# A change to a kernel

A Trainium2 kernel in raw Bass. Each change is traced through the code before it is run; then its result is given, and at the end why.

## The inputs

From the reference program:

~~~python
kernel_name = 'mk_flamingo_gated_d1_seqx_r4_bbd7c3'
~~~

The reference program's inputs, by name, type and shape:

~~~text
x: float32 [8, 256, 256]
ctx_1024: float32 [8, 120, 256]
g_xattn: float32 [1]
g_ffn: float32 [1]
L0_xattn_Wq: float32 [256, 256]
L0_xattn_bq: float32 [256]
L0_xattn_Wk: float32 [256, 256]
L0_xattn_bk: float32 [256]
L0_xattn_Wv: float32 [256, 256]
L0_xattn_bv: float32 [256]
L0_ffn_router_w: float32 [8, 256]
L0_ffn_gate_w: float32 [8, 704, 256]
L0_ffn_up_w: float32 [8, 704, 256]
L0_ffn_down_w: float32 [8, 256, 704]
~~~

## The kernel

This version passes the check below. Parts that the changes do not touch are left out, as marked.

~~~python
from contextlib import ExitStack
import concourse.bass as bass
from concourse import mybir
F32 = mybir.dt.float32
F32R = mybir.dt.float32r
BF16 = mybir.dt.bfloat16
I32 = mybir.dt.int32
U32 = mybir.dt.uint32
ALU = mybir.AluOpType
ACT = mybir.ActivationFunctionType
AX_X = mybir.AxisListType.X
P = 128
B, S, H = 8, 256, 256
K = 120
N = B * S
E, I = 8, 704
C = H // P
TB = S // P
NTOK = N // P
NT = (N + E - 1 + E * (P - 1)) // P
HALF = I // 2
CI = (I + P - 1) // P
LAST = I - (CI - 1) * P
RING = 4
GU = C * 4 * HALF
SPLIT = 3
RAW = 2
SURE = N // P
EPS = 1e-5
MAGIC = 0x5F3759DF
NORM = H ** -0.5
def flamingo_moe(nc, x, ctxT, g_x, g_f, WqT, WkT, Wv, bv, WrT, Wgu, Wd, WdL, out):
    with ExitStack() as stack:
        def sb(name, shape, dt=F32):
            return stack.enter_context(nc.sbuf_tensor(name, shape, dt))
        def sem(name):
            return stack.enter_context(nc.semaphore(name))
        rows = nc.dram_tensor("x1_rows", (N + 1, H), F32, kind="Internal").ap()
        raw_gu = sb("raw_gu", [P, RAW, GU])
        raw_d = sb("raw_d", [P, CI, H])
        wgu = sb("wgu", [P, SPLIT, 2, C, 4, HALF], F32R)
        wd = sb("wd", [P, SPLIT, 2, CI, H], F32R)
        xhT = sb("xhT", [P, 2, 2, C, P], F32R)
        hT = sb("hT", [P, 2, CI, P], F32R)
        ctx_sb = sb("ctx_sb", [P, C, B * K])
        wqT = sb("wqT", [P, C, H + 1])
        wkT = sb("wkT", [P, C, H + 1])
        wv = sb("wv", [P, C, H])
        wrT = sb("wrT", [P, C, E])
        bvb = sb("bvb", [P, H])
        gates = sb("gates", [P, 2])
        tg = sb("tg", [P, 2])
        tgn = sb("tgn", [P, 1])
        bvt = bvb
        wrc = sb("wrc", [P, C, E])
        ident = sb("ident", [P, P])
        ones_row = sb("ones_row", [1, P])
        tri = sb("tri", [P, P], BF16)
        ones_b = sb("ones_b", [P, P], BF16)
        iota_p = sb("iota_p", [P, 1])
        iota_lo = sb("iota_lo", [P, P], BF16)
        iota_hi = sb("iota_hi", [P, 1, NT])
        iota_t = sb("iota_t", [P, NTOK, 1])
        iota_e = sb("iota_e", [P, 1, E])
        starts = sb("starts", [P, NT, 1])
        MT = sb("MT", [P, C, H + 1])
        wqbk = sb("wqbk", [P, C + 1])
        A = sb("A", [P, C, B * K])
        brow = sb("brow", [P, B * K])
        V = sb("V", [P, B, H])
# ... lines 71 to 83 left out
        x1 = sb("x1", [P, 2, TB, H])
        st2 = sb("st2", [P, NTOK, 6])
        mv2 = sb("mv2", [P, NTOK, 2])
        rs2 = sb("rs2", [P, 2, NTOK])
        x1T = wkT[:, :, 0:H]
        pick = sb("pick", [P, NTOK])
        oh = sb("oh", [P, NTOK, E], BF16)
        cnt = sb("cnt", [P, 5, E])
        cnt_i = sb("cnt_i", [P, 2, E], I32)
        slot = sb("slot", [P, NTOK])
        slot_i = sb("slot_i", [P, 3, NTOK], I32)
        used = sb("used", [P, 1], I32)
        turn = sb("turn", [P, NT], I32)
        r3 = sb("r3", [P, NTOK, 3, 2], BF16)
        stat = sb("stat", [P, 2, NT])
        table = sb("table", [P, NT], I32)
        expert = sb("expert", [P, NT], I32)
        free_x = xin[:].rearrange("p t h -> p (t h)")
        free_a = A[:].rearrange("p c n -> p (c n)")
        def part(room, start, *dims):
            size = 1
            for d in dims:
                size *= d
            names = " ".join("abc"[:len(dims)])
            view = room[:, start:start + size]
            if len(dims) > 1:
                view = view.rearrange(f"p ({names}) -> p {names}", **dict(zip("abc", dims)))
            return view, start + size
        free_c = ctx_sb[:].rearrange("p c n -> p (c n)")
        ohhi, at = part(free_c, 0, NTOK, NT)
        ohlo, _ = part(free_c[:, at:at + NTOK * P // 2].bitcast(BF16), 0, NTOK, P)
        at += NTOK * P // 2
        uv, _ = part(free_c[:, at:at + NTOK * NT].bitcast(BF16), 0, NTOK, 2, NT)
        rsel, _ = part(V[:].rearrange("p b h -> p (b h)")[:, 0:NTOK * 3 * NT].bitcast(BF16), 0, NTOK, 6, NT)
        mean_w = V[:, B - 1, 0:P]
        free_m = MT[:].rearrange("p c n -> p (c n)")
        top8, at = part(free_m, 0, NTOK, 8)
        idx8, _ = part(free_m[:, at:at + NTOK * 8].bitcast(U32), 0, NTOK, 8)
        free_q = wqT[:].rearrange("p c n -> p (c n)")
        past, at = part(free_q, 0, NT, E)
        rk, at = part(free_q, at, NTOK, E)
        xg, at = part(free_x, 0, RING, H)
        og, at = part(free_x, at, RING, H)
        xh, at = part(free_x, at, 2, H)
        sg, at = part(free_x, at, I)
        hm, at = part(free_a, 0, I)
        slot_f, at = part(free_a, at, 2, NTOK)
        tabf, at = part(free_a, at, NT)
        tab2, at = part(free_a, at, NT)
        exf, at = part(free_a, at, NT)
        trf, at = part(free_a, at, 2, NT)
        rem, at = part(free_a, at, 2, NTOK, 2)
        ps = stack.enter_context(nc.psum_tensor("ps", [P, 8, 512], F32))
        d_x = [sem(f"d_x{i}") for i in range(B)]
        d_wv, d_wq, d_ctx, d_sm, d_g = sem("d_wv"), sem("d_wq"), sem("d_ctx"), sem("d_sm"), sem("d_g")
        d_w = [sem(f"d_w{e}") for e in range(E)]
        w_ready = sem("w_ready")
        a_hg, a_hd = sem("a_hg"), sem("a_hd")
        p_lg, p_ld = sem("p_lg"), sem("p_ld")
        k_pool = sem("k_pool")
        a_tg, v_tg = sem("a_tg"), sem("v_tg")
        t_mt, a_mt = sem("t_mt"), sem("a_mt")
        t_v, v_v = sem("t_v"), sem("v_v")
        t_a, a_a = sem("t_a"), sem("a_a")
        t_br, a_br = sem("t_br"), sem("a_br")
        v_chain = sem("v_chain")
        v_st1 = sem("v_st1")
        a_xn, t_t1, a_xnT = sem("a_xn"), sem("t_t1"), sem("a_xnT")
        t_s, v_max, a_exp = sem("t_s"), sem("v_max"), sem("a_exp")
        t_t2, a_pT, t_pv = sem("t_t2"), sem("a_pT"), sem("t_pv")
        v_x1, v_aggr = sem("v_x1"), sem("v_aggr")
        d_row = [sem("d_row0"), sem("d_row1")]
        d_zrow = sem("d_zrow")
        t_t3, a_x1T = sem("t_t3"), sem("a_x1T")
        t_wr, v_wrc = sem("t_wr"), sem("v_wrc")
        v_rsel, t_stat, v_stat = sem("v_rsel"), sem("t_stat"), sem("v_stat")
        v_sort = sem("v_sort")
        t_lg, v_oh = sem("t_lg"), sem("v_oh")
        t_rk, v_lo, t_tab, v_tab, v_exp = sem("t_rk"), sem("v_lo"), sem("t_tab"), sem("v_tab"), sem("v_exp")
        d_gath = [sem(f"d_gath{r}") for r in range(RING)]
        d_scat = [sem(f"d_scat{r}") for r in range(RING)]
        a_xh, t_tx, a_xhT, v_xhT = sem("a_xh"), sem("t_tx"), sem("a_xhT"), sem("v_xhT")
        t_gu, a_sg, v_h = sem("t_gu"), sem("a_sg"), sem("v_h")
        t_th, a_hT, v_hT = sem("t_th"), sem("a_hT"), sem("v_hT")
        t_y, v_out = sem("t_y"), sem("v_out")
        idle = {n: sem(f"idle_{n}") for n in ("pe", "act", "dve", "pool", "sp")}
        def after(eng, name, s, value):
            if isinstance(value, int):
                if value > 0:
                    eng.wait_ge(s, value)
            else:
                eng.wait_ge(s, value)
                eng.sem_inc(idle[name], 1)
        def every_tile(eng, name, tile, drain):
            for j in range(7):
                tile(j // 4 - 1 if j < 3 else 0, j + 1 if j < 3 else j - 3, first=(j == 0))
            with eng.Fori(1, (SURE - 3) // 4, 1) as m:
                for q in range(4):
                    tile(m, q)
            for j in range(3 + 4 * ((SURE - 3) // 4), SURE):
                tile((j - 3) // 4, (j - 3) % 4)
            n_used = eng.value_load(used[0:1, 0:1], min_val=SURE, max_val=NT)
            for j in range(SURE, NT + 1):
                if j < NT:
                    with eng.If(n_used > j):
                        tile((j - 3) // 4, (j - 3) % 4, ahead1=(j + 1 < NT), ahead2=(j + 2 < NT))
                        eng.sem_inc(idle[name], 1)
                with eng.If(n_used == j):
                    drain((j - 4) // 4, (j - 4) % 4)
        block = stack.enter_context(nc.Block())
        @block.sync
        def _(sp):
            def ap(t, c):
                return t.rearrange("(c p) n -> p c n", c=c)
            sp.dma_start(wkT[:], ap(WkT, C)).then_inc(d_wq, 16)
            sp.dma_start(wqT[:], ap(WqT, C)).then_inc(d_wq, 16)
            sp.dma_start(ctx_sb[:], ap(ctxT, C)).then_inc(d_ctx, 16)
            xv = x.rearrange("b (t p) h -> b p t h", p=P)
            for b in range(B):
                if b == 2:
                    sp.dma_start(wv[:], ap(Wv, C)).then_inc(d_wv, 16)
                sp.dma_start(xin[:, TB * b:TB * b + TB, :], xv[b]).then_inc(d_x[b], 16)
            def load_gu(e):
                if e >= RAW:
                    sp.wait_ge(a_hg, e - RAW + 1)
                    sp.wait_ge(p_lg, e - RAW + 1)
                sp.dma_start(raw_gu[:, e % RAW], Wgu[e]).then_inc(d_w[e], 16)
            def load_d(e):
                if e:
                    sp.wait_ge(a_hd, e)
                    sp.wait_ge(p_ld, e)
                sp.dma_start(raw_d[:, 0:CI - 1].rearrange("p c n -> p (c n)"), Wd[e]).then_inc(d_w[e], 16)
                sp.dma_start(raw_d[0:LAST, CI - 1, :], WdL[e]).then_inc(d_w[e], 16)
            load_gu(0)
            load_d(0)
            load_gu(1)
            for e in range(E):
                if e:
                    load_d(e)
                sp.wait_ge(d_w[e], 48)
                sp.sem_inc(w_ready, 1)
                if e + 2 < E:
                    load_gu(e + 2)
        @block.gpsimd
        def _(pool):
            kinds = [
                lambda: pool.memset(ident[:], 0.0),
                lambda: pool.memset(tri[:], 1.0),
                lambda: pool.memset(ones_b[:], 1.0),
                lambda: pool.memset(ones_row[:], 1.0),
                lambda: pool.memset(mean_w, 1.0 / H),
            ]
            for make in kinds:
                make().then_inc(k_pool, 1)
            fl = dict(allow_small_or_imprecise_dtypes=True)
            pool.wait_ge(k_pool, 5)
            pool.affine_select(out=ident[:], in_=ident[:], compare_op=ALU.not_equal, fill=1.0, base=0,
                               pattern=[[-1, P]], channel_multiplier=1).then_inc(k_pool, 1)
            pool.affine_select(out=tri[:], in_=tri[:], compare_op=ALU.is_gt, fill=0.0, base=0,
                               pattern=[[1, P]], channel_multiplier=-1).then_inc(k_pool, 1)
            pool.iota(iota_p[:], pattern=[[0, 1]], base=0, channel_multiplier=1, **fl).then_inc(k_pool, 1)
            pool.iota(iota_lo[:], pattern=[[1, P]], base=0, channel_multiplier=0, **fl).then_inc(k_pool, 1)
            pool.iota(iota_e[:].rearrange("p a b -> p (a b)"), pattern=[[1, E]], base=0, channel_multiplier=0, **fl).then_inc(k_pool, 1)
            pool.iota(iota_hi[:].rearrange("p a b -> p (a b)"), pattern=[[1, NT]], base=0, channel_multiplier=0, **fl).then_inc(k_pool, 1)
            pool.iota(iota_t[:].rearrange("p a b -> p (a b)"), pattern=[[1, NTOK]], base=-NTOK, channel_multiplier=0, **fl).then_inc(k_pool, 1)
            pool.iota(starts[:].rearrange("p a b -> p (a b)"), pattern=[[P, NT]], base=0, channel_multiplier=0, **fl).then_inc(k_pool, 1)
            def low_gu(slot, raw):
                for c in range(C):
                    hi = wgu[:, slot, 0, c].rearrange("p o g n -> p (o g n)").bitcast(F32)
                    lo = wgu[:, slot, 1, c].rearrange("p o g n -> p (o g n)")
                    src = raw_gu[:, raw, GU // C * c:GU // C * (c + 1)].rearrange("p o n -> p (o n)")
                    ins = pool.tensor_tensor(lo, src, hi, ALU.subtract)
                ins.then_inc(p_lg, 1)
            def low_d(slot):
                pool.tensor_tensor(wd[:, slot, 1, 0:CI - 1, :].rearrange("p o c n -> p (o c n)"),
                                   raw_d[:, 0:CI - 1, :].rearrange("p c n -> p (c n)"),
                                   wd[:, slot, 0, 0:CI - 1, :].rearrange("p o c n -> p (o c n)").bitcast(F32),
                                   ALU.subtract)
                pool.tensor_tensor(wd[0:LAST, slot, 1, CI - 1, :].rearrange("p o n -> p (o n)"),
                                   raw_d[0:LAST, CI - 1, :],
                                   wd[0:LAST, slot, 0, CI - 1, :].rearrange("p o n -> p (o n)").bitcast(F32),
                                   ALU.subtract).then_inc(p_ld, 1)
            for e in range(SPLIT):
                pool.wait_ge(a_hg, e + 1)
                low_gu(slice(e, e + 1), slice(e % RAW, e % RAW + 1))
                pool.wait_ge(a_hd, e + 1)
                low_d(slice(e, e + 1))
            for par in range(2):
                pool.wait_ge(d_row[par], 16 * (B // 2))
            pool.wait_ge(d_zrow, 16)
            pool.wait_ge(v_tab, 1)
            def gather(j):
                pool.indirect_dma_start(
                    out=xg[:, j % RING, :], out_offset=None, in_=rows,
                    in_offset=bass.IndirectOffsetOnAxis(ap=table[:, j:j + 1], axis=0)).then_inc(d_gath[j % RING], 16)
            def scatter(j):
                pool.indirect_dma_start(
                    out=out, out_offset=bass.IndirectOffsetOnAxis(ap=table[:, j:j + 1], axis=0),
                    in_=og[:, j % RING, :], in_offset=None, bounds_check=N - 1,
                    oob_is_err=False).then_inc(d_scat[j % RING], 16)
            def tile(j):
                if 1 < j:
                    now = pool.value_load(turn[0:1, j - 1:j], min_val=0, max_val=1)
                    with pool.If(now > 0):
                        e = pool.value_load(expert[0:1, j - 2:j - 1], min_val=0, max_val=E - 1 - SPLIT)
                        after(pool, "pool", a_hd, e + SPLIT + 1)
                        low_d(bass.ds(e % SPLIT, 1))
                if 0 < j < NT - 1:
                    now = pool.value_load(turn[0:1, j:j + 1], min_val=0, max_val=1)
                    with pool.If(now > 0):
                        e = pool.value_load(expert[0:1, j - 1:j], min_val=0, max_val=E - 1 - SPLIT)
                        after(pool, "pool", a_hg, e + SPLIT + 1)
                        low_gu(bass.ds(e % SPLIT, 1), bass.ds((e + SPLIT) % RAW, 1))
                pool.wait_ge(v_out, j + 1)
                if j + RING < NT:
                    gather(j + RING)
                scatter(j)
            for j in range(RING):
                gather(j)
            for j in range(SURE):
                tile(j)
            n_used = pool.value_load(used[0:1, 0:1], min_val=SURE, max_val=NT)
            for j in range(SURE, NT + 1):
                if j < NT:
                    with pool.If(n_used > j):
                        tile(j)
                with pool.If(n_used == j):
                    for r in range(RING):
                        pool.wait_ge(d_scat[r], 16 * len(range(r, j, RING)))
                    pool.sem_inc(idle["pool"], 1)
        @block.scalar
        def _(act):
            rv = rows[0:N].rearrange("(b t p) h -> b p t h", p=P, t=TB)
            act.dma_start(gates[:, 0:1], g_x.to_broadcast([P, 1])).then_inc(d_g, 16)
            act.dma_start(gates[:, 1:2], g_f.to_broadcast([P, 1])).then_inc(d_g, 16)
            act.dma_start(bvb[:], bv.to_broadcast([P, H])).then_inc(d_sm, 16)
            act.dma_start(wrT[:], WrT.rearrange("(c p) n -> p c n", c=C)).then_inc(d_sm, 16)
            act.wait_ge(d_g, 32)
            act.activation(tg[:], gates[:], ACT.Tanh).then_inc(a_tg, 1)
            act.wait_ge(t_mt, 1)
            for m in range(C):
                act.activation(MT[:, m, :], ps[:, 4 + m, 0:H + 1], ACT.Copy).then_inc(a_mt, 1)
            act.activation(wqbk[:, 0:C], ps[:, 4, 300:300 + C], ACT.Copy, scale=-1.0).then_inc(a_mt, 1)
            act.activation(wqbk[0:1, C:C + 1], ps[0:1, 5, 300:301], ACT.Copy, scale=-1.0).then_inc(a_mt, 1)
            def norm1(i):
                act.wait_ge(v_st1, 1 if i < 2 else 2)
                if i:
                    act.wait_ge(t_t1, i)
                for k in range(TB):
                    t = TB * i + k
                    ins = act.activation(xn[:, k, :], xin[:, t, :], ACT.Identity,
                                         scale=rs1[:, t:t + 1], bias=nm1[:, t:t + 1])
                ins.then_inc(a_xn, 1)
            def turned1(i):
                act.wait_ge(t_t1, i + 1)
                if i:
                    act.wait_ge(t_s, i)
                act.activation(xnT[:].rearrange("p c s -> p (c s)"), ps[:, 0, :], ACT.Copy).then_inc(a_xnT, 1)
            def exps(i):
                act.wait_ge(v_max, i + 1)
                if i:
                    act.wait_ge(t_t2, i)
                for k in range(TB):
                    t = TB * i + k
                    ins = act.activation(prob[:, k, :], ps[:, 2, K * k:K * k + K], ACT.Exp, scale=-1.0,
                                         bias=negmax[:, t:t + 1], accum_out=ssum[:, t:t + 1])
                ins.then_inc(a_exp, 1)
            def turned2(i):
                act.wait_ge(t_t2, i + 1)
                if i:
                    act.wait_ge(t_pv, i)
                act.activation(pT[:], ps[0:K, 3, 0:S], ACT.Copy).then_inc(a_pT, 1)
            def turned3(i):
                act.wait_ge(t_t3, i + 1)
                if i:
                    act.wait_ge(t_lg, i)
                act.activation(x1T, ps[:, 1, :].rearrange("p (c s) -> p c s", c=C), ACT.Copy).then_inc(a_x1T, 1)
            def high(src, dst):
                return act.activation(dst, src, ACT.Copy)
            def high_gu(slot, raw, c):
                return high(raw_gu[:, raw, GU // C * c:GU // C * (c + 1)].rearrange("p o n -> p (o n)"),
                            wgu[:, slot, 0, c].rearrange("p o g n -> p (o g n)"))
            def high_d(slot):
                high(raw_d[:, 0:CI - 1, :].rearrange("p c n -> p (c n)"),
                     wd[:, slot, 0, 0:CI - 1, :].rearrange("p o c n -> p (o c n)"))
                high(raw_d[0:LAST, CI - 1, :], wd[0:LAST, slot, 0, CI - 1, :].rearrange("p o n -> p (o n)")).then_inc(a_hd, 1)
            norm1(0)
            act.wait_ge(a_mt, C + 2)
            for q in range(4):
                n, m = q // 2, q % 2
                act.wait_ge(t_a, q + 1)
                act.activation(A[:, m, 480 * n:480 * n + 480], ps[:, q, 0:480], ACT.Identity, scale=-1.0,
                               bias=wqbk[:, m:m + 1]).then_inc(a_a, 1)
            for n in range(2):
                act.wait_ge(t_br, n + 1)
                act.activation(brow[0:1, 480 * n:480 * n + 480], ps[0:1, 6 + n, 0:480], ACT.Identity, scale=-1.0,
                               bias=wqbk[0:1, C:C + 1]).then_inc(a_br, 1)
            turned1(0)
            norm1(1)
            for i in range(B):
                exps(i)
                if i + 1 < B:
                    turned1(i + 1)
                if i:
                    act.wait_ge(v_x1, i)
                    act.dma_start(rv[i - 1], x1[:, (i - 1) % 2]).then_inc(d_row[(i - 1) % 2], 16)
                    turned3(i - 1)
                turned2(i)
                if i + 2 < B:
                    norm1(i + 2)
                if i // 2 < SPLIT:
                    act.wait_ge(w_ready, i // 2 + 1)
                    if i % 2:
                        high_d(slice(i // 2, i // 2 + 1))
                    else:
                        slot, raw = slice(i // 2, i // 2 + 1), slice(i // 2 % RAW, i // 2 % RAW + 1)
                        high_gu(slot, raw, 0)
                        high_gu(slot, raw, 1).then_inc(a_hg, 1)
            act.wait_ge(v_x1, B)
            act.dma_start(rv[B - 1], x1[:, (B - 1) % 2]).then_inc(d_row[(B - 1) % 2], 16)
            act.dma_start(rows[N:N + 1, :], x1[0:1, (B - 1) % 2, 0, :]).then_inc(d_zrow, 16)
            turned3(B - 1)
            def gathered(m, q):
                j = 4 * m + 3 + q
                r = (3 + q) % RING
                after(act, "act", d_gath[r], 16 * (m + (3 + q) // RING + 1))
                after(act, "act", t_tx, j - 1)
                act.activation(xh[:, (3 + q) % 2, :], xg[:, r, 0:H], ACT.Identity,
                               scale=stat[:, 0, bass.ds(j, 1)], bias=stat[:, 1, bass.ds(j, 1)]).then_inc(a_xh, 1)
            def turned_x(m, q):
                j = 4 * m + 3 + q
                after(act, "act", t_tx, j + 1)
                after(act, "act", t_gu, 4 * (j - 1))
                act.activation(xhT[:, (3 + q) % 2, 0].rearrange("p c t -> p (c t)"), ps[:, 7, 0:H],
                               ACT.Copy).then_inc(a_xhT, 1)
            def turned_h(m, q):
                j = 4 * m + 3 + q
                after(act, "act", t_th, j + 1)
                after(act, "act", t_y, j)
                act.activation(hT[:, 0, 0:4, :].rearrange("p c t -> p (c t)"), ps[:, 4, :], ACT.Copy).then_inc(a_hT, 1)
                act.activation(hT[:, 0, 4, :], ps[:, 5, 0:P], ACT.Copy)
                act.activation(hT[0:LAST, 0, 5, :], ps[0:LAST, 5, P:2 * P], ACT.Copy).then_inc(a_hT, 1)
            def silu(m, q, half):
                j = 4 * m + 3 + q
                after(act, "act", t_gu, 4 * j + 2 * half + 1)
                after(act, "act", v_h, 2 * (j - 1) + half + 1)
                act.activation(sg[:, HALF * half:HALF * half + HALF], ps[:, 2 * half, 0:HALF],
                               ACT.Silu).then_inc(a_sg, 1)
            def silus_and_split(m, q):
                j = 4 * m + 3 + q
                now = act.value_load(turn[0:1, bass.ds(j, 1)], min_val=0, max_val=1)
                with act.If(now > 0):
                    e = act.value_load(expert[0:1, bass.ds(j - 1, 1)], min_val=0, max_val=E - 1 - SPLIT)
                    after(act, "act", w_ready, e + SPLIT + 1)
                    slot, raw = bass.ds(e % SPLIT, 1), bass.ds((e + SPLIT) % RAW, 1)
                    silu(m, q, 0)
                    high_gu(slot, raw, 0)
                    silu(m, q, 1)
                    high_gu(slot, raw, 1).then_inc(a_hg, 1)
                    after(act, "act", t_y, j)
                    high_d(slot)
                with act.Else():
                    silu(m, q, 0)
                    silu(m, q, 1)
                act.sem_inc(idle["act"], 1)
            def tile(m, q, first=False, ahead1=True, ahead2=True):
                if not first:
                    turned_h(m, q - 1)
                if ahead1:
                    turned_x(m, q + 1)
                if ahead2:
                    gathered(m, q + 2)
                if ahead1 and not first:
                    silus_and_split(m, q)
                else:
                    silu(m, q, 0)
                    silu(m, q, 1)
            act.wait_ge(v_stat, 1)
            gathered(-1, 1)
            turned_x(-1, 1)
            gathered(-1, 2)
            every_tile(act, "act", tile, turned_h)
        @block.tensor
        def _(pe):
            pe.wait_ge(d_wq, 32)
            for m in range(C):
                for c in range(C):
                    pe.matmul(ps[:, 4 + m, 0:H + 1], wkT[:, c, P * m:P * m + P], wqT[:, c, :],
                              start=(c == 0), stop=(c == C - 1))
            for m in range(C):
                for c in range(C):
                    pe.matmul(ps[:, 4, 300 + m:301 + m], wqT[:, c, P * m:P * m + P], wkT[:, c, H:H + 1],
                              start=(c == 0), stop=(c == C - 1))
            for c in range(C):
                last = pe.matmul(ps[0:1, 5, 300:301], wqT[:, c, H:H + 1], wkT[:, c, H:H + 1],
                                 start=(c == 0), stop=(c == C - 1))
            last.then_inc(t_mt, 1)
            pe.wait_ge(d_ctx, 16)
            pe.wait_ge(a_mt, C + 2)
            for q in range(4):
                n, m = q // 2, q % 2
# ... lines 485 to 498 left out
            def turn1(i):
                pe.wait_ge(a_xn, i + 1)
                if i:
                    pe.wait_ge(a_xnT, i)
                for k in range(TB):
                    for c in range(C):
                        last = pe.transpose(ps[:, 0, S * c + P * k:S * c + P * k + P],
                                            xn[:, k, P * c:P * c + P], ident[:])
                last.then_inc(t_t1, 1)
            def context(i):
                if i:
                    pe.wait_ge(v_v, i)
                for c in range(C):
                    last = pe.matmul(ps[0:K, 6, 0:H], ctx_sb[:, c, K * i:K * i + K], wv[:, c, :],
                                     start=(c == 0), stop=(c == C - 1))
                last.then_inc(t_v, 1)
            def scores(i):
                pe.wait_ge(a_xnT, i + 1)
                if i:
                    pe.wait_ge(a_exp, i)
                for k in range(TB):
                    for c in range(C):
                        pe.matmul(ps[:, 2, K * k:K * k + K], xnT[:, c, P * k:P * k + P],
                                  A[:, c, K * i:K * i + K], start=(c == 0), stop=False)
                    last = pe.matmul(ps[:, 2, K * k:K * k + K], ones_row[:], brow[0:1, K * i:K * i + K],
                                     start=False, stop=True)
                last.then_inc(t_s, 1)
            def turn2(i):
                pe.wait_ge(a_exp, i + 1)
                if i:
                    pe.wait_ge(a_pT, i)
                for k in range(TB):
                    last = pe.transpose(ps[0:K, 3, P * k:P * k + P], prob[:, k, :], ident[:])
                last.then_inc(t_t2, 1)
            def values(i):
                pe.wait_ge(a_pT, i + 1)
                pe.wait_ge(v_v, i + 1)
                if i:
                    pe.wait_ge(v_x1, i)
                for k in range(TB):
                    last = pe.matmul(ps[:, 4, H * k:H * k + H], pT[:, P * k:P * k + P], V[0:K, i, :],
                                     start=True, stop=True)
                last.then_inc(t_pv, 1)
            def turn3(i):
                pe.wait_ge(v_x1, i + 1)
                if i:
                    pe.wait_ge(a_x1T, i)
                for k in range(TB):
                    for c in range(C):
                        last = pe.transpose(ps[:, 1, S * c + P * k:S * c + P * k + P],
                                            x1[:, i % 2, k, P * c:P * c + P], ident[:])
                last.then_inc(t_t3, 1)
            def logits(i):
                pe.wait_ge(a_x1T, i + 1)
                pe.wait_ge(v_wrc, 1)
                if i:
                    pe.wait_ge(v_oh, i)
                for k in range(TB):
                    for c in range(C):
                        last = pe.matmul(ps[:, 5, E * k:E * k + E], x1T[:, c, P * k:P * k + P], wrc[:, c, :],
                                         start=(c == 0), stop=(c == C - 1))
                last.then_inc(t_lg, 1)
# ... lines 561 to 599 left out
            def turn_x(m, q):
                j = 4 * m + 3 + q
                after(pe, "pe", a_xh, j + 1)
                after(pe, "pe", v_xhT, j)
                for c in range(C):
                    last = pe.transpose(ps[:, 7, P * c:P * c + P], xh[:, (3 + q) % 2, P * c:P * c + P], ident[:])
                last.then_inc(t_tx, 1)
            def turn_h(m, q):
                j = 4 * m + 3 + q
                after(pe, "pe", v_h, 2 * (j + 1))
                after(pe, "pe", v_hT, j)
                for c in range(CI):
                    rows_ = P if c < CI - 1 else LAST
                    last = pe.transpose(ps[0:rows_, 4 + c // 4, P * (c % 4):P * (c % 4) + P],
                                        hm[:, P * c:P * c + rows_], ident[:])
                last.then_inc(t_th, 1)
            PASSES = [(0, 0), (0, 1), (1, 0)]
            def up(m, q):
                j = 4 * m + 3 + q
                e = pe.value_load(expert[0:1, bass.ds(j, 1)], min_val=0, max_val=E - 1)
                after(pe, "pe", p_lg, e + 1)
                after(pe, "pe", v_xhT, j + 1)
                slot = bass.ds(e % SPLIT, 1)
                for g in range(4):
                    for c in range(C):
# ... lines 625 to 630 left out
            def down(m, q):
                j = 4 * m + 3 + q
                e = pe.value_load(expert[0:1, bass.ds(j, 1)], min_val=0, max_val=E - 1)
                after(pe, "pe", p_ld, e + 1)
                after(pe, "pe", v_hT, j + 1)
                after(pe, "pe", v_out, j)
                slot = bass.ds(e % SPLIT, 1)
                for c in range(CI):
                    rows_ = P if c < CI - 1 else LAST
                    for x_part, w_part in PASSES:
                        last = pe.matmul(ps[:, 6, 0:H], hT[0:rows_, x_part, c, :],
                                         wd[0:rows_, slot, w_part, c, :].rearrange("p o n -> p (o n)"),
                                         start=(c == 0 and (x_part, w_part) == (0, 0)),
                                         stop=(c == CI - 1 and (x_part, w_part) == PASSES[-1]))
                last.then_inc(t_y, 1)
            def tile(m, q, first=False, ahead1=True, ahead2=True):
                if not first:
                    turn_h(m, q - 1)
                if ahead1:
                    turn_x(m, q + 1)
                up(m, q)
                if not first:
                    down(m, q - 1)
            def drain(m, q):
                turn_h(m, q)
                down(m, q)
# ... lines 657 to 659 left out
        def _(dve):
            chained = [0]
            def link(ins):
                chained[0] += 1
                ins.then_inc(v_chain, 1)
                dve.wait_ge(v_chain, chained[0])
            def newton(chain, var, mean, rs, nm, n):
                ve, y, a = nwt[:, 0, 0:n], nwt[:, 1, 0:n], nwt[:, 2, 0:n]
                chain(dve.tensor_scalar(ve, var, EPS, None, ALU.add))
                chain(dve.tensor_scalar(nwt[:, 3, 0:n].bitcast(I32), ve.bitcast(I32), 1, None, ALU.logical_shift_right))
                chain(dve.tensor_scalar(y.bitcast(I32), nwt[:, 3, 0:n].bitcast(I32), -1.0, float(MAGIC), ALU.mult, ALU.add))
                for step in range(3):
                    chain(dve.tensor_tensor(a, y, y, ALU.mult))
                    chain(dve.tensor_tensor(a, a, ve, ALU.mult))
                    chain(dve.tensor_scalar(a, a, -0.5, 1.5, ALU.mult, ALU.add))
                    chain(dve.tensor_tensor(rs if step == 2 else y, a, y, ALU.mult))
                return dve.scalar_tensor_tensor(out=nm, in0=mean, scalar=-1.0, in1=rs, op0=ALU.mult, op1=ALU.mult)
            for lo, hi in ((0, 2), (2, B)):
                for b in range(lo, hi):
# ... lines 679 to 687 left out
                if lo == 0:
                    dve.wait_ge(a_tg, 1)
                    link(dve.tensor_scalar(tgn[:], tg[:, 0:1], NORM, None, ALU.mult))
                    dve.wait_ge(d_sm, 32)
                    link(dve.tensor_scalar(bvt[:], bvb[:], tgn[:, 0:1], None, ALU.mult))
            dve.wait_ge(t_wr, 1)
            for c in range(C):
                ins = dve.tensor_tensor(wrc[:, c, :], wrT[:, c, :], ps[:, 5, 0:E], ALU.subtract)
            ins.then_inc(v_wrc, 1)
            def context(i):
                dve.wait_ge(t_v, i + 1)
                dve.scalar_tensor_tensor(out=V[0:K, i, :], in0=ps[0:K, 6, 0:H], scalar=tgn[0:K, 0:1], in1=bvt[0:K, :],
                                         op0=ALU.mult, op1=ALU.add).then_inc(v_v, 1)
            def minima(i):
                dve.wait_ge(t_s, i + 1)
                dve.tensor_reduce(negmax[:, TB * i:TB * i + TB], ps[:, 2, 0:TB * K].rearrange("p (t k) -> p t k", k=K),
                                  AX_X, ALU.min).then_inc(v_max, 1)
# ... lines 705 to 717 left out
            def statistics(i):
                dve.wait_ge(v_x1, i + 1)
                for k in range(TB):
                    ins = dve.bn_stats(st2[:, TB * i + k, :], x1[:, i % 2, k, :])
                link(ins)
                for k in range(TB):
                    ins = dve.bn_aggr(mv2[:, TB * i + k, :], st2[:, TB * i + k, :])
                ins.then_inc(v_aggr, 1)
            def route(i):
                dve.wait_ge(t_lg, i + 1)
                for k in range(TB):
                    ins = dve.max(top8[:, TB * i + k, :], ps[:, 5, E * k:E * k + E])
                link(ins)
                for k in range(TB):
                    ins = dve.max_index(idx8[:, TB * i + k, :], top8[:, TB * i + k, :], ps[:, 5, E * k:E * k + E])
                ins.then_inc(v_oh, 1)
# ... lines 734 to 768 left out
            link(dve.tensor_copy(slot_i[:, 0, :], slot[:]))
            dve.tensor_scalar(slot_i[:, 1, :], slot_i[:, 0, :], P - 1, None, ALU.bitwise_and)
            link(dve.tensor_scalar(slot_i[:, 2, :], slot_i[:, 0, :], 7, None, ALU.logical_shift_right))
            link(dve.tensor_copy(slot_f[:], slot_i[:, 1:3, :]))
            for t in range(NTOK):
                dve.tensor_scalar(ohlo[:, t, :], iota_lo[:], slot_f[:, 0, t:t + 1], None, ALU.is_equal)
            link(dve.tensor_tensor(ohhi[:], iota_hi[:].to_broadcast([P, NTOK, NT]), slot_f[:, 1, :].unsqueeze(2).to_broadcast([P, NTOK, NT]), ALU.is_equal))
            dve.tensor_tensor(uv[:, :, 0, :], ohhi[:], iota_t[:].to_broadcast([P, NTOK, NT]), ALU.mult)
            dve.tensor_scalar(uv[:, :, 1, :], ohhi[:], iota_p[:, 0:1], None, ALU.mult).then_inc(v_lo, 1)
            link(dve.tensor_tensor(past[:], starts[:].to_broadcast([P, NT, E]), cnt[:, 2:3, :].to_broadcast([P, NT, E]), ALU.is_ge))
            link(dve.tensor_reduce(exf[:], past[:], AX_X, ALU.add))
            link(dve.tensor_scalar(exf[:], exf[:], float(E - 1), None, ALU.min))
            dve.memset(trf[:, 1, 0:1], 0.0)
            dve.tensor_tensor(trf[:, 0, 1:NT], exf[:, 1:NT], exf[:, 0:NT - 1], ALU.subtract)
            link(dve.tensor_scalar(trf[:, 1, 1:NT], exf[:, 0:NT - 1], float(E - 1 - SPLIT), None, ALU.is_le))
            link(dve.tensor_tensor(trf[:, 1, 1:NT], trf[:, 0, 1:NT], trf[:, 1, 1:NT], ALU.mult))
            dve.tensor_copy(turn[:], trf[:, 1, :])
            dve.tensor_copy(expert[:], exf[:])
            link(dve.tensor_copy(cnt_i[:, 0, 0:1], ends[:, E - 1:E]))
            dve.tensor_scalar(used[:], cnt_i[:, 0, 0:1], 7, None, ALU.logical_shift_right).then_inc(v_exp, 1)
            dve.wait_ge(t_tab, 1)
            link(dve.tensor_scalar(tabf[:], ps[:, 2, 0:NT], float(P), float(N), ALU.mult, ALU.add))
# ... lines 791 to 795 left out
            link(ins)
            for part_ in range(3):
                link(dve.tensor_copy(r3[:, :, part_, :], rem[:, part_ % 2]))
                if part_ < 2:
                    link(dve.tensor_tensor(rem[:, 1 - part_ % 2], rem[:, part_ % 2], r3[:, :, part_, :], ALU.subtract))
            dve.tensor_tensor(rsel, ohhi.unsqueeze(2).to_broadcast([P, NTOK, 6, NT]),
                              r3[:].rearrange("p t a b -> p t (a b)").unsqueeze(3).to_broadcast([P, NTOK, 6, NT]),
                              ALU.mult).then_inc(v_rsel, 1)
            dve.wait_ge(t_stat, 1)
            flat = stat[:].rearrange("p a n -> p (a n)")
            link(dve.tensor_copy(flat, ps[:, 3, 4 * NT:6 * NT]))
            link(dve.tensor_tensor(flat, ps[:, 3, 2 * NT:4 * NT], flat, ALU.add))
            dve.tensor_tensor(flat, ps[:, 3, 0:2 * NT], flat, ALU.add).then_inc(v_stat, 1)
            def turned_x(m, q):
                j = 4 * m + 3 + q
                after(dve, "dve", a_xhT, j + 1)
                par = (3 + q) % 2
                dve.tensor_tensor(xhT[:, par, 1].rearrange("p c t -> p (c t)"), ps[:, 7, 0:H],
                                  xhT[:, par, 0].rearrange("p c t -> p (c t)").bitcast(F32), ALU.subtract).then_inc(v_xhT, 1)
            def turned_h(m, q):
                j = 4 * m + 3 + q
                after(dve, "dve", a_hT, 2 * j + 1)
                dve.tensor_tensor(hT[:, 1, 0:4, :].rearrange("p c t -> p (c t)"), ps[:, 4, :],
                                  hT[:, 0, 0:4, :].rearrange("p c t -> p (c t)").bitcast(F32), ALU.subtract)
                after(dve, "dve", a_hT, 2 * j + 2)
                dve.tensor_tensor(hT[:, 1, 4, :], ps[:, 5, 0:P], hT[:, 0, 4, :].bitcast(F32), ALU.subtract)
                dve.tensor_tensor(hT[0:LAST, 1, 5, :], ps[0:LAST, 5, P:2 * P], hT[0:LAST, 0, 5, :].bitcast(F32),
                                  ALU.subtract).then_inc(v_hT, 1)
            def gated(m, q):
                j = 4 * m + 3 + q
                for half in range(2):
                    after(dve, "dve", a_sg, 2 * j + half + 1)
                    after(dve, "dve", t_gu, 4 * j + 2 * half + 2)
                    after(dve, "dve", t_th, j)
                    n = slice(HALF * half, HALF * half + HALF)
                    dve.tensor_tensor(hm[:, n], sg[:, n], ps[:, 2 * half + 1, 0:HALF], ALU.mult).then_inc(v_h, 1)
            def finish(m, q):
                j = 4 * m + 3 + q
                r = (3 + q) % RING
                after(dve, "dve", t_y, j + 1)
                after(dve, "dve", d_scat[r], 16 * (m + (3 + q) // RING))
                dve.scalar_tensor_tensor(out=og[:, r, :], in0=ps[:, 6, 0:H], scalar=tg[:, 1:2], in1=xg[:, r, 0:H],
                                         op0=ALU.mult, op1=ALU.add).then_inc(v_out, 1)
            def tile(m, q, first=False, ahead1=True, ahead2=True):
                if not first:
                    turned_h(m, q - 1)
                if ahead1:
                    turned_x(m, q + 1)
                gated(m, q)
                if not first:
                    finish(m, q - 1)
            def drain(m, q):
                turned_h(m, q)
                finish(m, q)
            turned_x(-1, 1)
            every_tile(dve, "dve", tile, drain)
def kernel(x, ctx_1024, g_xattn, g_ffn, L0_xattn_Wq, L0_xattn_bq, L0_xattn_Wk, L0_xattn_bk, L0_xattn_Wv,
           L0_xattn_bv, L0_ffn_router_w, L0_ffn_gate_w, L0_ffn_up_w, L0_ffn_down_w):
    import numpy as np
    import concourse.bacc as bacc
    from concourse.bass_utils import run_bass_kernel_spmd
    def arr(a):
        return np.ascontiguousarray(a)
    gate, up, down = (np.asarray(a) for a in (L0_ffn_gate_w, L0_ffn_up_w, L0_ffn_down_w))
    gu = np.stack([gate.reshape(E, 2, HALF, C, P), up.reshape(E, 2, HALF, C, P)], axis=2)
    gu = gu.transpose(0, 5, 4, 1, 2, 3).reshape(E, P, C * 4 * HALF)
    dT = down.transpose(0, 2, 1)
    cut = (CI - 1) * P
    arrays = {
        "x": x, "ctxT": np.asarray(ctx_1024).reshape(B * K, H).T,
        "g_x": np.asarray(g_xattn).reshape(1, 1), "g_f": np.asarray(g_ffn).reshape(1, 1),
        "WqT": np.concatenate([np.asarray(L0_xattn_Wq).T, np.asarray(L0_xattn_bq).reshape(H, 1)], axis=1),
        "WkT": np.concatenate([np.asarray(L0_xattn_Wk).T, np.asarray(L0_xattn_bk).reshape(H, 1)], axis=1),
        "Wv": L0_xattn_Wv, "bv": np.asarray(L0_xattn_bv).reshape(1, H),
        "WrT": np.asarray(L0_ffn_router_w).T, "Wgu": gu,
        "Wd": dT[:, :cut].reshape(E, CI - 1, P, H).transpose(0, 2, 1, 3).reshape(E, P, (CI - 1) * H),
        "WdL": dT[:, cut:],
    }
    arrays = {f"in_{k}": arr(a) for k, a in arrays.items()}
    nc = bacc.Bacc("TRN2", target_bir_lowering=False, num_devices=1)
    args = [nc.dram_tensor(k, a.shape, mybir.dt.from_np(a.dtype), kind="ExternalInput").ap() for k, a in arrays.items()]
    out = nc.dram_tensor("out", (N, H), F32, kind="ExternalOutput").ap()
    flamingo_moe(nc, *args, out)
    r = run_bass_kernel_spmd(nc, [arrays], core_ids=[0])
    return r.results[0]["out"].reshape(B, S, H)
~~~

## The check

Each version is built for the chip and then run in the instruction-level simulator with its race detector on. The run must end, and the outputs must be finite and agree with the reference within bounds. A version can fail by a data race, a semaphore race, a deadlock, NaN or inf, wrong values, a read of memory that it has not written, or a refusal by the build. The simulator fills memory that was never written with NaN and refuses most reads of bytes that still belong to an earlier tile.

## Change 1, to the kernel above

~~~diff
--- before.py
+++ after.py
@@ -22,6 +22,8 @@
 CI = (I + P - 1) // P
 LAST = I - (CI - 1) * P
 RING = 4
+SEATS = 8
+AHEAD = 6
 GU = C * 4 * HALF
 SPLIT = 3
 RAW = 2
@@ -122,22 +124,24 @@
         free_q = wqT[:].rearrange("p c n -> p (c n)")
         past, at = part(free_q, 0, NT, E)
         rk, at = part(free_q, at, NTOK, E)
-        xg, at = part(free_x, 0, RING, H)
+        xg, at = part(free_x, 0, SEATS, H)
         og, at = part(free_x, at, RING, H)
-        xh, at = part(free_x, at, 2, H)
         sg, at = part(free_x, at, I)
         hm, at = part(free_a, 0, I)
+        xh, at = part(free_a, at, 2, H)
         slot_f, at = part(free_a, at, 2, NTOK)
         tabf, at = part(free_a, at, NT)
         tab2, at = part(free_a, at, NT)
         exf, at = part(free_a, at, NT)
         trf, at = part(free_a, at, 2, NT)
         rem, at = part(free_a, at, 2, NTOK, 2)
+        def seat(j):
+            return xg[:, bass.ds(j % SEATS, 1), :].rearrange("p o h -> p (o h)")
         ps = stack.enter_context(nc.psum_tensor("ps", [P, 8, 512], F32))
         d_x = [sem(f"d_x{i}") for i in range(B)]
         d_wv, d_wq, d_ctx, d_sm, d_g = sem("d_wv"), sem("d_wq"), sem("d_ctx"), sem("d_sm"), sem("d_g")
-        d_w = [sem(f"d_w{e}") for e in range(E)]
-        w_ready = sem("w_ready")
+        d_gu, d_d = [sem(f"d_gu{e}") for e in range(E)], [sem(f"d_d{e}") for e in range(E)]
+        gu_ready, d_ready = sem("gu_ready"), sem("d_ready")
         a_hg, a_hd = sem("a_hg"), sem("a_hd")
         p_lg, p_ld = sem("p_lg"), sem("p_ld")
         k_pool = sem("k_pool")
@@ -207,21 +211,23 @@
                 if e >= RAW:
                     sp.wait_ge(a_hg, e - RAW + 1)
                     sp.wait_ge(p_lg, e - RAW + 1)
-                sp.dma_start(raw_gu[:, e % RAW], Wgu[e]).then_inc(d_w[e], 16)
+                sp.dma_start(raw_gu[:, e % RAW], Wgu[e]).then_inc(d_gu[e], 16)
             def load_d(e):
                 if e:
                     sp.wait_ge(a_hd, e)
                     sp.wait_ge(p_ld, e)
-                sp.dma_start(raw_d[:, 0:CI - 1].rearrange("p c n -> p (c n)"), Wd[e]).then_inc(d_w[e], 16)
-                sp.dma_start(raw_d[0:LAST, CI - 1, :], WdL[e]).then_inc(d_w[e], 16)
+                sp.dma_start(raw_d[:, 0:CI - 1].rearrange("p c n -> p (c n)"), Wd[e]).then_inc(d_d[e], 16)
+                sp.dma_start(raw_d[0:LAST, CI - 1, :], WdL[e]).then_inc(d_d[e], 16)
             load_gu(0)
             load_d(0)
             load_gu(1)
             for e in range(E):
+                sp.wait_ge(d_gu[e], 16)
+                sp.sem_inc(gu_ready, 1)
                 if e:
                     load_d(e)
-                sp.wait_ge(d_w[e], 48)
-                sp.sem_inc(w_ready, 1)
+                sp.wait_ge(d_d[e], 32)
+                sp.sem_inc(d_ready, 1)
                 if e + 2 < E:
                     load_gu(e + 2)
         @block.gpsimd
@@ -274,7 +280,7 @@
             pool.wait_ge(v_tab, 1)
             def gather(j):
                 pool.indirect_dma_start(
-                    out=xg[:, j % RING, :], out_offset=None, in_=rows,
+                    out=xg[:, j % SEATS, :], out_offset=None, in_=rows,
                     in_offset=bass.IndirectOffsetOnAxis(ap=table[:, j:j + 1], axis=0)).then_inc(d_gath[j % RING], 16)
             def scatter(j):
                 pool.indirect_dma_start(
@@ -282,23 +288,19 @@
                     in_=og[:, j % RING, :], in_offset=None, bounds_check=N - 1,
                     oob_is_err=False).then_inc(d_scat[j % RING], 16)
             def tile(j):
-                if 1 < j:
-                    now = pool.value_load(turn[0:1, j - 1:j], min_val=0, max_val=1)
-                    with pool.If(now > 0):
-                        e = pool.value_load(expert[0:1, j - 2:j - 1], min_val=0, max_val=E - 1 - SPLIT)
-                        after(pool, "pool", a_hd, e + SPLIT + 1)
-                        low_d(bass.ds(e % SPLIT, 1))
                 if 0 < j < NT - 1:
                     now = pool.value_load(turn[0:1, j:j + 1], min_val=0, max_val=1)
                     with pool.If(now > 0):
                         e = pool.value_load(expert[0:1, j - 1:j], min_val=0, max_val=E - 1 - SPLIT)
                         after(pool, "pool", a_hg, e + SPLIT + 1)
                         low_gu(bass.ds(e % SPLIT, 1), bass.ds((e + SPLIT) % RAW, 1))
+                        after(pool, "pool", a_hd, e + SPLIT + 1)
+                        low_d(bass.ds(e % SPLIT, 1))
                 pool.wait_ge(v_out, j + 1)
-                if j + RING < NT:
-                    gather(j + RING)
+                if j + AHEAD < NT:
+                    gather(j + AHEAD)
                 scatter(j)
-            for j in range(RING):
+            for j in range(AHEAD):
                 gather(j)
             for j in range(SURE):
                 tile(j)
@@ -392,7 +394,7 @@
                 if i + 2 < B:
                     norm1(i + 2)
                 if i // 2 < SPLIT:
-                    act.wait_ge(w_ready, i // 2 + 1)
+                    act.wait_ge(d_ready if i % 2 else gu_ready, i // 2 + 1)
                     if i % 2:
                         high_d(slice(i // 2, i // 2 + 1))
                     else:
@@ -408,7 +410,7 @@
                 r = (3 + q) % RING
                 after(act, "act", d_gath[r], 16 * (m + (3 + q) // RING + 1))
                 after(act, "act", t_tx, j - 1)
-                act.activation(xh[:, (3 + q) % 2, :], xg[:, r, 0:H], ACT.Identity,
+                act.activation(xh[:, (3 + q) % 2, :], seat(j), ACT.Identity,
                                scale=stat[:, 0, bass.ds(j, 1)], bias=stat[:, 1, bass.ds(j, 1)]).then_inc(a_xh, 1)
             def turned_x(m, q):
                 j = 4 * m + 3 + q
@@ -434,12 +436,13 @@
                 now = act.value_load(turn[0:1, bass.ds(j, 1)], min_val=0, max_val=1)
                 with act.If(now > 0):
                     e = act.value_load(expert[0:1, bass.ds(j - 1, 1)], min_val=0, max_val=E - 1 - SPLIT)
-                    after(act, "act", w_ready, e + SPLIT + 1)
+                    after(act, "act", gu_ready, e + SPLIT + 1)
                     slot, raw = bass.ds(e % SPLIT, 1), bass.ds((e + SPLIT) % RAW, 1)
                     silu(m, q, 0)
                     high_gu(slot, raw, 0)
                     silu(m, q, 1)
                     high_gu(slot, raw, 1).then_inc(a_hg, 1)
+                    after(act, "act", d_ready, e + SPLIT + 1)
                     after(act, "act", t_y, j)
                     high_d(slot)
                 with act.Else():
@@ -834,7 +837,7 @@
                 r = (3 + q) % RING
                 after(dve, "dve", t_y, j + 1)
                 after(dve, "dve", d_scat[r], 16 * (m + (3 + q) // RING))
-                dve.scalar_tensor_tensor(out=og[:, r, :], in0=ps[:, 6, 0:H], scalar=tg[:, 1:2], in1=xg[:, r, 0:H],
+                dve.scalar_tensor_tensor(out=og[:, r, :], in0=ps[:, 6, 0:H], scalar=tg[:, 1:2], in1=seat(j),
                                          op0=ALU.mult, op1=ALU.add).then_inc(v_out, 1)
             def tile(m, q, first=False, ahead1=True, ahead2=True):
                 if not first:
~~~

### Trace

1. Hunks in order.
 - Constants `SEATS = 8`, `AHEAD = 6`.
 - Views: `xg` grows to 8 seats, `xh` moves from `free_x` to `free_a`, and `seat(j)` is new.
 - Semaphores: `d_w`/`w_ready` become `d_gu`, `d_d`/`gu_ready`, `d_ready`.
 - Sync: loads count on the new semaphores, and `gu_ready` rises before `load_d(e)`.
 - Pool: `gather` writes `j % SEATS` but still counts on `d_gath[j % RING]`. `low_d` moves into the branch of `low_gu`. `gather(j + AHEAD)` and a prologue of six gathers replace four.
 - Scalar: the prologue waits for one of two semaphores, `gathered` reads `seat(j)`, and the split waits for `gu_ready`, then `d_ready`.
 - Vector: `finish` reads `seat(j)`.

2. Space in the views. `xin` holds TB*B*H = 4096 words: `xg` 2048, `og` to 3072, `sg` to 3776, so it fits. NT = (2048+7+1016)//128 = 23. `free_a` has 1920 words: `hm` 704, `xh` to 1216, `slot_f` to 1248, `tabf`, `tab2`, `exf` to 1317, `trf` to 1363, `rem` to 1427. Both fit and no tensor grows.

3. Is `xh` in `A` written while `A` is still read? PE reads `A` in `scores(i)`. ACT passes `act.wait_ge(v_max, i + 1)` for i = 7, behind `t_s` = 8, and then `act.wait_ge(v_stat, 1)`, before the first `gathered`. The new `xh` words share nothing with `hm` or with the scratch after them. This place is in order.

4. Do six seats written at once meet late readers of `xin`? Pool first waits for both `d_row` totals, `d_zrow` and `v_tab`. The row stores follow `v_x1`, and the last `norm1` precedes the last block's attention. The lines that form `x1` are left out (residual), but their result is what `v_x1` announces. `og` moved to words 2048..3071 of the same dead room, and its first write needs `t_y` = 1.

5. Seat reuse. At tile j Pool waits `v_out >= j + 1`, then gathers j+6 into (j+6) % 8, the seat of tile j-2. For j = 2 that is tile 8 into seat 0; tile 0 was finished when `v_out` reached 1. ACT's read of seat 0 precedes `a_xh`, the matmuls and `v_out`. For j = 16 tile 22 goes to seat 6, last held by tile 14. The seats themselves are not overwritten early.

6. Indices. In the loop j = 4*m+3+q, so m = 1, q = 0 gives 7 and seat 7. In the prologue `gathered(-1, 1)` gives j = 0 and seat 0. The `ds(... , 1)` plus `rearrange` form is the one `wgu` and `wd` already use. `seat(j)` is [128, 256] fp32 in SBUF, a legal input for ACT and for DVE, and `finish` still has one PSUM tensor input.

7. The sync queue. x = 0: `d_gu[0]` = 16 raises `gu_ready` to 1, `d_d[0]` = 32 raises `d_ready` to 1, and `load_gu(2)` waits `a_hg`, `p_lg` >= 1. x = 1: `gu_ready` goes to 2, then `load_d(1)` waits `a_hd`, `p_ld` >= 1. ACT at i = 0 needs `gu_ready` 1, i = 1 `d_ready` 1, i = 2 `gu_ready` 2, i = 3 `d_ready` 2. No ring of waits forms. Each `d_gu[e]` has one DMA and wait 16; each `d_d[e]` has two DMAs and is waited for only at its total, 32.

8. Can Pool's earlier `low_d` block? Suppose `turn[j]` = 1, e the expert of tile j-1. Pool waits `a_hg >= e+4`, subtracts, then waits `a_hd >= e+4`. ACT raises `a_hd` in tile j after `d_ready >= e+4` and `t_y >= j`. `t_y` = j is `down(j-1)`, which needs `v_out >= j-1`, that is `finish(j-2)`, with `d_scat` counts of tile j-6. Scatter j-1 is already issued before Pool enters tile j, and gathers up to j+5 are issued, so ACT's `gathered` for j+2 is fed. SP's `load_d(e+3)` needs `a_hd`, `p_ld` >= e+3, from the preceding turn. No cycle.

9. Is the low half of `wd` overwritten under `down(j-1)`? Pool's `a_hd` wait follows ACT's `after(act, "act", t_y, j)`, so expert e's last down product is complete. `low_gu` follows `a_hg`, raised after `silu` of tile j, hence after `up(j-1)`. The turn test `0 < j < NT - 1` matches ACT's `ahead1 and not first`.

10. The gather semaphores. The question is whether `d_gath[r] >= 16*(k+1)` still names one gather. Before the change the prologue issued tiles 0..3, one per semaphore, and tile 4 followed `v_out >= 1`, behind the consumption of gather 0. Now `for j in range(AHEAD): gather(j)` issues 0, 1, 2, 3, 4, 5 with no wait between them. Gathers 0 and 4 both do `.then_inc(d_gath[0], 16)`, and gathers 1 and 5 both use `d_gath[1]`.

11. The consumer. `gathered(-1, 1)` computes j = 0, r = 0 and waits 16*(-1 + 1 + 1) = 16 on `d_gath[0]`, then reads seat 0. Gather 4's increments to seat 4 can contribute to those 16. `gathered(-1, 2)` has the same trouble with gathers 1 and 5. Could the common Pool queue close this? The Trainium skill's DMA page says SWDGE posts +1 from each of 16 engines finishing independently, and that two DMAs in flight sharing one semaphore can let the lower wait pass before the earlier one has landed. It asks for one semaphore per in-flight slot. Queue order alone does not keep a later DMA's increments out of the lower count.

12. Steady state. At tile j = 0 Pool gathers tile 6 after `v_out >= 1`, on `d_gath[2]`, which gather 2 uses. `v_out` = 1 comes from DVE `finish(0)` inside tile 1. ACT reads tile 2 in tile 0, and `t_tx` 2 is in DVE's past by then, so gather 2 is probably consumed. At j = 2 gather 8 shares `d_gath[0]` with gather 4; `v_out` = 3 is raised in DVE's tile 3 after `turned_x` of tile 4, so gather 4 has been consumed. Later overlaps are thus closed by `v_out`, since ACT's lead is two tiles. The two pairs of the prologue, (0, 4) and (1, 5), have no such line.

13. Weighing. Views, seat reuse, weight loads and the moved `low_d` hold together. The fault is that threshold 16 on `d_gath[0]` and `d_gath[1]` can be met by increments of two unordered gathers. The same gap leaves ACT's read of seats 0 and 1 unordered with its gather, a data race as a second form. The ambiguous wait is met on every schedule, since six gathers are always issued together. Expected: the version fails with a semaphore race on `d_gath`, with a remaining chance that the detector treats one Pool queue as ordered.

Verdict before the run: it fails with a semaphore race (chance of passing: 17 in 100).

### Result

The version failed with a semaphore race.

~~~text
SemaphoreRace: Activation (I-2707) waits for semaphore $177 d_gath0 >= 16, which can be met by Pool (I-188) (incremented it to 16) and also by Pool (I-200) (incremented it to 32): on hardware the wait may pass after either.
~~~

## Trying a fix

Steps 10 and 11 found this: Activation (I-2707) waiting for d_gath0 >= 16 is `gathered(-1, 1)`, while Pool (I-188) and Pool (I-200) are gathers 0 and 4. The repair must order each gather's increments after the preceding gather's increments on that semaphore.

~~~diff
--- before.py
+++ after.py
@@ -280,4 +280,6 @@
             pool.wait_ge(v_tab, 1)
             def gather(j):
+                if j >= RING:
+                    pool.wait_ge(d_gath[j % RING], 16 * (j // RING))
                 pool.indirect_dma_start(
                     out=xg[:, j % SEATS, :], out_offset=None, in_=rows,
~~~

Gather j now starts only after all j // RING earlier gathers on its semaphore have landed, so no increment of gather 4 or 5 can stand in for gather 0 or 1. The later pairs get the same order. Six gathers, eight seats and all counts remain. Pool's new waits depend only on gathers already issued, so they cannot close a ring; a fault in the moved views or weight loads is the remaining risk. Chance of passing: 90 in 100.

The patched version passed the check.

The run confirms that gathers 4 and 5 may no longer stand in for 0 and 1; the patched version was not run on a chip. The patch cures the fault and gives up only the overlap in flight of gather 4 with gather 0 and of gather 5 with gathers 0 and 1. "must order" is too strong: order after ACT's wait would also serve. From gather 6 on `v_out` already gave the order, so the wait in the prologue loop alone would do.

## Why change 1 failed

An increment that a wait for at least a count leaves out is safe when it is ordered after the wait, or after the increments counted. The detector's message applies that rule. The Trainium skill's DMA page supports it: on trn2 such sharing showed stale partitions, so a chip could read an unlanded seat. Before the change, `pool.wait_ge(v_out, j + 1)` with j = 0 protected these lines.

The trace in hindsight. The forecast before the first run was right. Steps 10 and 11 decided it, and both hold.

Step 12 is right in its conclusion but leans on "probably" and on `t_tx` 2. DVE's `finish(0)` follows `turned_x` of tile 2, which needs `a_xhT` >= 3 and so `t_tx` and `a_xh` >= 3. In general `finish(j)` follows ACT's read of gather j+2, the one sharing a semaphore with gather j+6.

The result settles the doubt of step 13 whether one Pool queue counts as ordered. The data race it named as a second form is closed in the patched version by the same wait, since the count of 16 then stands for gather 0 or 1 alone. Step 4 rested partly on left-out lines.

To carry over. When a prefetch depth is raised above the number of completion semaphores, list for each wait the DMAs that raise its semaphore, and check that the increments which the wait does not count are ordered after that wait or after the increments that it counts; more buffer seats alone do not help.
